# A change to a kernel

A Trainium2 kernel in raw Bass. Each change is traced through the code before it is run; then its result is given, and at the end why.

## The inputs

From the reference program:

~~~python
kernel_name = 'mk_macaron_d1_jaxref_r8_854fd5'
~~~

The reference program's inputs, by name, type and shape:

~~~text
L0_attn_x: float32 [8, 512, 128]
L0_attn_w_qkv: float32 [128, 192]
L0_attn_w_o: float32 [128, 128]
L0_ffn_w_gate: float32 [352, 128]
L0_ffn_w_up: float32 [352, 128]
L0_ffn_w_down: float32 [128, 352]
~~~

## The kernel

This version passes the check below. Parts that the changes do not touch are left out, as marked.

~~~python
import concourse.bass as bass
from concourse import mybir
from contextlib import ExitStack
def macaron_block(nc, x_in, w_qkv, w_o, w_gate, w_up, w_down, rope, out):
    F32, F32R, U32, I32 = mybir.dt.float32, mybir.dt.float32r, mybir.dt.uint32, mybir.dt.int32
    ALU = mybir.AluOpType
    ACT = mybir.ActivationFunctionType
    AX = mybir.AxisListType.X
    P = 128
    NB, T, D = x_in.shape
    NT = T // P
    FF = w_gate.shape[0]
    HD, G = 8, 4
    H = w_o.shape[0] // HD
    J = H // G
    HK = H + G
    QKV = w_qkv.shape[1]
    FC = -(-FF // P)
    FP = FC * P
    LAST = FF - (FC - 1) * P
    BLK = 16
    XB, HB = T // BLK * D // P, FF // BLK
    ROWS = 4 * HD
    ATT_SCALE = float(HD) ** -0.5
    UP = 2.0 ** 22
    FLOOR = 1.5 * UP
    MAGIC = 1597463007.0
    FIRST, END = -2, NB
    LOOP = (2, NB - 2)
    def has(it):
        inner = not isinstance(it, int)
        return {
            "p1": inner or it <= NB - 3, "q": inner or -1 <= it <= NB - 2, "a": inner or 0 <= it < NB,
            "o": inner or it >= 1, "f2": inner or it >= 2, "v": inner or 0 <= it < NB,
        }
    def linear(it, at):
        if isinstance(it, int):
            return at(it)
        step = at(LOOP[0] + 1) - at(LOOP[0])
        assert all(at(n + 1) - at(n) == step for n in range(LOOP[0], LOOP[1]))
        return it * step + (at(LOOP[0]) - LOOP[0] * step)
# ... lines 42 to 73 stand in the diff
    def wait_apart(eng, sem, value, passed):
        eng.wait_ge(sem, value)
        if not isinstance(value, int):
            eng.sem_inc(passed, 1)
# ... lines 78 to 83 left out
    with ExitStack() as ctx:
        def sb(name, cols, dt=F32):
            return ctx.enter_context(nc.sbuf_tensor(name, [P, cols], dt))
        def sem(name):
            return ctx.enter_context(nc.semaphore(name))
# ... lines 89 to 92 left out
        rope_sb = sb("rope_sb", 2 * NT * HD)
        half = sb("half", NT)
        wqkv_sb = sb("wqkv_sb", QKV)
        wo_sb = sb("wo_sb", D)
        W = 3 * FP
        probs = [sb(f"probs{i}", PCOLS) for i in range(2)]
        wraw, wa, wabs, wt = (probs[1][:, n * W:(n + 1) * W] for n in range(4))
        wq = probs[0][:, 0:W]
        wmax, wscale, winv = (sb(n, W // BLK) for n in ("wmax", "wscale", "winv"))
        wgT, wuT, wdT = sb("wgT", FP), sb("wuT", FP), sb("wdT", FP)
        class Prep:
            def __init__(self, s, quantised=True):
                self.stats, self.mv = sb(s + "stats", NT * 6), sb(s + "mv", NT * 2)
                self.ve, self.rstd = sb(s + "ve", NT), sb(s + "rstd", NT)
                self.xn, self.xT = sb(s + "xn", T), sb(s + "xT", T)
# ... lines 108 to 114 left out
        p1, p2, pq = Prep("p1"), Prep("p2"), Prep("pq", quantised=False)
        th, h, ha, habs, hq = ([sb(f"{n}{i}", FF) for i in range(2)] for n in ("th", "h", "ha", "habs", "hcode"))
        h1, hsum = sb("silu_gate", FF), sb("hsum", FF)
        hmax, hscale, hinv = ([sb(f"{n}{i}", HB) for i in range(2)] for n in ("hmax", "hscale", "hinv"))
        hquant, hT = ([sb(f"{n}{i}", FP) for i in range(2)] for n in ("hquant", "hT"))
        R = HK * NT
        qk, sq, rc, rs, rot = (sb(n, R * HD) for n in ("qk", "sq", "rc", "rs", "rot"))
# ... lines 122 to 126 left out
        kT = sb("kT", T, F32R)
        qT = sb("qT", G * T, F32R)
# ... lines 129 to 131 left out
        rden = sb("rden", NT * J)
        o_tok = sb("o_tok", NT * D)
        oT = sb("oT", T)
        scores = ctx.enter_context(nc.psum_tensor("scores", [P, 2048], F32))
        pv_bank = ctx.enter_context(nc.psum_tensor("pv_bank", [P, 512], F32))
        bank_a = ctx.enter_context(nc.psum_tensor("bank_a", [P, 512], F32))
        bank_b = ctx.enter_context(nc.psum_tensor("bank_b", [P, 512], F32))
        misc_bank = ctx.enter_context(nc.psum_tensor("misc_bank", [P, 512], F32))
        s_x0, s_xrest, s_rope, s_wqkv, s_wo, s_wload, s_stored = sems(
            "x0_loaded x_loaded rope_loaded wqkv_loaded wo_loaded w_loaded stored")
        s_wzero, s_zero, s_ident, s_const = sems("w_zeroed zeroed ident_ready const_ready")
        s_wmax, s_wscale, s_winv, s_wa, s_wabs, s_wt, s_wcode, s_wq, s_wT, s_wevac = sems(
# ... lines 144 to 152 stand in the diff
        s_k = [sem(f"kz_loaded{g}") for g in range(G)]
        s_v, s_score, s_exp, s_mask, s_pv, s_pve, s_rden, s_ox = sems(
            "v_ready scores_ready exp_ready probs_masked pv_done pv_evacuated rden_ready attention_added")
        NEWTON = 14
        xs = lambda b, t, n=1: x[:, bass.ds(b * (NT * D) + t * D, n * D)]
        blocks = lambda ap: ap.rearrange("p (a c) -> p a c", c=BLK)
        spread = lambda ap, n: ap.unsqueeze(2).to_broadcast([P, ap.shape[1], n])
# ... lines 160 to 168 left out
        def _(sp):
# ... lines 170 to 178 left out
            sp.dma_start(wraw[:, 2 * FP:2 * FP + FF], w_down).then_inc(s_wload, 16)
            for n in range(1, NB):
                sp.dma_start(xd[:, n, :, :], xv[:, n, :, :]).then_inc(s_xrest, 16)
            sp.dma_start(rope_sb[:, :], rope).then_inc(s_rope, 16)
            sp.dma_start(wqkv_sb[:, :], w_qkv).then_inc(s_wqkv, 16)
            sp.dma_start(wo_sb[:, :], w_o).then_inc(s_wo, 16)
# ... lines 185 to 191 stand in the diff
                    sp.wait_ge(s_evac, misc(it, "KT"))
                    for g in range(G):
                        if s["a"]:
                            sp.wait_ge(s_score, it * (G * NC) + (g + 1) * NC)
                        for j in range(J):
# ... lines 197 to 203 stand in the diff
            run(sp, body)
        @block.gpsimd
        def _(pool):
            pool.memset(wraw[:, :], 0.0).then_inc(s_wzero, 1)
            pool.memset(ident[:, :], 0.0).then_inc(s_zero, 1)
            pool.wait_ge(s_zero, 1)
            pool.affine_select(out=ident[:, :], in_=ident[:, :], compare_op=ALU.not_equal, fill=1.0, base=0,
                               pattern=[[-1, P]], channel_multiplier=1).then_inc(s_ident, 1)
# ... lines 212 to 220 left out
            def scale_x(p, b):
                pool.wait_ge(p.s_inv, b + 1)
                pool.tensor_tensor(blocks(p.a[:, :]), blocks(p.xn[:, :]), spread(p.inv[:, :], BLK),
                                   ALU.mult).then_inc(p.s_a, 1)
            def quantise_x(p, b):
                pool.wait_ge(p.s_q, b + 1)
                pool.tensor_tensor(blocks(p.xq[:, :]), blocks(p.q[:, :]), spread(p.scale[:, :], BLK),
                                   ALU.mult).then_inc(p.s_xq, 1)
            def scale_h(u):
                n, i = u[0], u[3] % 2
                pool.wait_ge(s_hinv, n + 1)
                pool.tensor_tensor(blocks(ha[i][:, :]), blocks(h[i][:, :]), spread(hinv[i][:, :], BLK),
                                   ALU.mult).then_inc(s_ha, 1)
            def quantise_h(u):
                n, i = u[0], u[3] % 2
                pool.wait_ge(s_hcode, n + 1)
                pool.tensor_tensor(blocks(hquant[i][:, 0:FF]), blocks(hq[i][:, :]), spread(hscale[i][:, :], BLK),
                                   ALU.mult).then_inc(s_hq, 1)
            def mask(it, g, kt):
                wait_apart(pool, s_exp, it * (G * NC) + g * NC + READY[kt], s_pool_passed)
                pr = probs[g % 2][:, poff[kt]:poff[kt] + J * width[kt]].rearrange("p (j n) -> p j n", j=J)[:, :, 0:P]
                pool.affine_select(out=pr, in_=pr, compare_op=ALU.is_ge, fill=0.0, base=0,
# ... lines 243 to 293 stand in the diff
            act.wait_ge(s_wa, 1)
            act.activation(wabs[:, :], wa[:, :], ACT.Abs, scale=UP).then_inc(s_wabs, 1)
            for n, (bank, dst) in enumerate(((bank_a, wgT), (bank_b, wuT), (misc_bank, wdT))):
                act.wait_ge(s_wT, n + 1)
                act.activation(dst[:, :], bank[:, 0:FP], ACT.Copy).then_inc(s_wevac, 1)
            def abs_h(u):
                n, i = u[0], u[3] % 2
                act.wait_ge(s_ha, n + 1)
# ... lines 302 to 308 stand in the diff
                act.wait_ge(s_hT, n + 1)
                act.activation(hT[i][:, :], bank_a[:, 0:FP], ACT.Copy).then_inc(s_hTe, 1)
            def abs_x(p, b):
                act.wait_ge(p.s_a, b + 1)
                act.activation(p.abs[:, :], p.a[:, :], ACT.Abs, scale=UP).then_inc(p.s_abs, 1)
            def evac(it, name, dst):
                act.wait_ge(s_filled, misc(it, name))
                act.activation(dst, misc_bank[:, :], ACT.Copy).then_inc(s_evac, 1)
            def exps(it, n):
                g, (kt, j0, nj, step) = n // NC, CHUNKS[n % NC]
                act.wait_ge(s_score, it * (G * NC) + n + 1)
                wait(act, s_pv, it * (G * NT) + (g - 2) * NT + kt + 1)
                src = scores[:, (n % 2) * 1024:(n % 2) * 1024 + nj * step].rearrange("p (j n) -> p j n", j=nj)[:, :, 0:width[kt]]
                at = poff[kt] + j0 * width[kt]
                dst = probs[g % 2][:, at:at + nj * width[kt]].rearrange("p (j n) -> p j n", j=nj)
                act.activation(dst, src, ACT.Exp, scale=ATT_SCALE).then_inc(s_exp, 1)
            def evac_pv(it, g):
                act.wait_ge(s_pv, it * (G * NT) + (g + 1) * NT)
                act.activation(pv_sb[g % 2][:, :], pv_bank[:, :], ACT.Copy).then_inc(s_pve, 1)
            def evac_qkv(it, half_):
                act.wait_ge(s_filled, misc(it, f"QKV{half_}"))
                wait(act, s_v, it + 1)
                n = NT // 2
                src = misc_bank[:, 0:n * QKV].rearrange("p (t c) -> p t c", t=n)
                act.activation(qk[:, :].rearrange("p (t c) -> p t c", t=NT)[:, n * half_:n * half_ + n, :],
# ... lines 334 to 442 stand in the diff
                dve.scalar_tensor_tensor(out=xs(b, t), in0=bank_b[:, 0:D], scalar=0.25, in1=xs(b, t), op0=ALU.mult,
                                         op1=ALU.add).then_inc(s_x, 1)
            def norm_pv(it, b, g):
                dve.wait_ge(s_filled, misc(it, f"PVT{g}"))
                src = misc_bank[:, :].rearrange("p (n c) -> p n c", c=32)
# ... lines 448 to 491 stand in the diff
                inv = rinv[:, :].rearrange("p (t h) -> p t h", t=NT)
                for dst, lo, n in ((qn, 0, H), (kn, H, G)):
# ... lines 494 to 559 stand in the diff
        def _(pe):
            pe.wait_ge(s_ident, 1)
            pe.wait_ge(s_wq, 1)
            for n, bank in enumerate((bank_a, bank_b, misc_bank)):
                for c in range(FC):
                    ins = pe.transpose(bank[:, c * P:(c + 1) * P], wq[:, n * FP + c * P:n * FP + (c + 1) * P], ident[:, :])
                ins.then_inc(s_wT, 1)
            pe.wait_ge(s_wevac, FC)
# ... lines 568 to 581 stand in the diff
                if after:
                    pe.wait_ge(s_gread, n + 2)
                for c in range(FC):
                    ins = pe.transpose(bank_a[:, c * P:(c + 1) * P], hquant[i][:, c * P:(c + 1) * P], ident[:, :])
                ins.then_inc(s_hT, 1)
            def down(u, after):
# ... lines 588 to 591 left out
                for c in range(FC):
                    rows = P if c < FC - 1 else LAST
                    ins = pe.matmul(bank_b[:, 0:D], hT[i][0:rows, c * P:(c + 1) * P], wdT[0:rows, c * P:(c + 1) * P],
                                    start=c == 0, stop=c == FC - 1)
                ins.then_inc(s_down, 1)
            def score(it, n):
# ... lines 598 to 603 stand in the diff
                    head = J * g + j0 + m
                    ins = pe.matmul(scores[:, at:at + width[kt]], kz[:, head * T + kt * P:head * T + (kt + 1) * P],
                                    qT[:, g * T + kt * P:(g + 1) * T], start=True, stop=True, skip_group_check=True)
                ins.then_inc(s_score, 1)
            def pv(it, g, kt):
# ... lines 609 to 619 left out
            def misc_transposes(it, name, source):
                begin_misc(it, name)
                for t in range(NT):
                    ins = pe.transpose(misc_bank[:, t * P:(t + 1) * P], source(t), ident[:, :])
                ins.then_inc(s_filled, 1)
            def tiles(buf):
                return lambda t: buf[:, t * P:(t + 1) * P]
            def pv_tokens(it, b, g):
                pe.wait_ge(s_pve, b * G + g + 1)
                misc_transposes(it, f"PVT{g}", tiles(pv_sb[g % 2]))
            def q_source(g):
                at = lambda t: (t * H + J * g) * ROWS
# ... lines 632 to 719 stand in the diff
    import numpy as np
    half = head // 2
    inv = (1.0 / np.float32(theta) ** (np.arange(half, dtype=np.float32) / np.float32(half))).astype(np.float32)
    ang = np.arange(tokens, dtype=np.float32)[:, None] * inv[None, :]
# ... lines 724 to 743 left out
~~~

## The check

Each version is built for the chip and then run in the instruction-level simulator with its race detector on. The run must end, and the outputs must be finite and agree with the reference within bounds. A version can fail by a data race, a semaphore race, a deadlock, NaN or inf, wrong values, a read of memory that it has not written, or a refusal by the build. The simulator fills memory that was never written with NaN and refuses most reads of bytes that still belong to an earlier tile. The race detector takes semaphore waits and drains, with what follows from them, as order. Queue order serves between TensorE's matmuls and transposes, except in the row-tile case below; on another engine it does not order a compute instruction's write after an earlier compute instruction's read, whatever the distance. It also counts as data races, when nothing orders them, two engines on one PSUM bank and 32-partition quadrant, reads included; two matmuls from different row tiles of one tiling mode into one bank and quadrant; and two Pool instructions in which different Q7 cores both read or both write the same 16 partitions, the cores being counted from each operand's start partition. A wait on an engine's compute instruction covers its earlier compute instructions. Most reads of SBUF or PSUM bytes last written under another tensor's name are refused, padding included.

## Change 1, to the kernel above

~~~diff
--- before.py
+++ after.py
@@ -42,32 +42,33 @@
     def unit_slots(it):
         s, slots = has(it), {}
         if s["f2"]:
-            slots |= {0: (2, it - 2, 2), 1: (2, it - 2, 3)}
+            slots |= {t: (2, it - 2, t) for t in range(NT)}
         if s["p1"]:
-            slots |= {2 + t: (1, it + 2, t) for t in range(NT)}
-        if s["o"]:
-            slots |= {6: (2, it - 1, 0), 7: (2, it - 1, 1)}
+            slots |= {NT + t: (1, it + 2, t) for t in range(NT)}
         if isinstance(it, int) and it == END:
-            slots |= {8: (2, it - 1, 2), 9: (2, it - 1, 3)}
+            slots |= {NT + t: (2, it - 1, t) for t in range(NT)}
         return slots
     def units(it):
         first = linear(it, lambda n: sum(len(unit_slots(m)) for m in range(FIRST, n)))
         found = {k: (first + n, *u) for n, (k, u) in enumerate(sorted(unit_slots(it).items()))}
         if isinstance(it, int) and it < LOOP[0]:
             return found, None
-        return found, (first - 1, 2, it - 2, 1)
+        if isinstance(it, int) and it > NB - 2:
+            return found, (first - 1, 2, it - 3, NT - 1)
+        return found, (first - 1, 1, it + 1, NT - 1)
     def ends_units(it):
         return isinstance(it, int) and (it < 1 or it == END)
     def misc_order(it):
         s = has(it)
-        return ((["PVT3"] if s["o"] else []) + (["OT"] if s["o"] else []) + (["X1T"] if s["p1"] else [])
-                + (["O"] if s["o"] else []) + (["PVT0"] if s["a"] else []) + (["XQT"] if s["q"] else [])
-                + (["QKV0", "QKV1"] if s["q"] else []) + (["PVT1"] if s["a"] else [])
-                + (["X2T"] if s["o"] else []) + (["PVT2"] if s["a"] else [])
-                + (["KT", "QT0", "QT1", "QT2", "QT3"] if s["q"] else []))
+        a, o, q, p = s["a"], s["o"], s["q"], s["p1"]
+        return [name for there, name in (
+            (a, "QT3"), (o, "PVT2"), (o, "PVT3"), (o, "OT"), (q, "XQT"), (o, "O"), (q, "QKV0"), (q, "QKV1"),
+            (p, "X1T"), (a, "PVT0"), (a, "PVT1"), (o, "X2T"), (q, "KT"), (q, "QT0"), (q, "QT1"), (q, "QT2")) if there]
     def misc(it, name):
         base = linear(it, lambda n: sum(len(misc_order(m)) for m in range(FIRST, n)))
         return base + misc_order(it).index(name) + 1
+    def misc_before(it, name):
+        return misc(it - 1, name) if isinstance(it, int) else misc(it, name) - len(misc_order(it))
     def wait(eng, sem, value):
         if not isinstance(value, int) or value > 0:
             eng.wait_ge(sem, value)
@@ -144,9 +145,9 @@
             "w_max w_scale w_inv w_scaled w_abs w_sum w_code w_quantised w_transposed w_evacuated")
         s_filled, s_evac = sems("misc_filled misc_evacuated")
         s_pool_passed, s_dve_passed = sems("pool_passed dve_passed")
-        (s_gu, s_th, s_gread, s_uread, s_hmax, s_hscale, s_hinv, s_ha, s_habs, s_hsum, s_hcode, s_hq, s_hT, s_hTe,
+        (s_gate, s_up, s_th, s_gread, s_uread, s_hmax, s_hscale, s_hinv, s_ha, s_habs, s_hsum, s_hcode, s_hq, s_hT, s_hTe,
          s_down, s_x) = sems(
-            "gate_up_ready tanh_ready gate_read h_ready h_max h_scale h_inv h_scaled h_abs h_sum h_code h_quantised "
+            "gate_ready up_ready tanh_ready gate_read h_ready h_max h_scale h_inv h_scaled h_abs h_sum h_code h_quantised "
             "h_transposed hT_evacuated down_ready x_updated")
         s_ss, s_sq, s_nrm, s_rinv, s_rc, s_rs, s_rot, s_rn, s_hi, s_lo = sems(
             "qk_sumsq qk_squared newton qk_inv rope_cos rope_sin rotated qk_normed parts_high parts_low")
@@ -185,7 +186,7 @@
             def body(it):
                 s, (mine, _) = has(it), units(it)
                 if s["f2"]:
-                    sp.wait_ge(s_x, mine[1][0] + 1)
+                    sp.wait_ge(s_x, mine[NT - 1][0] + 1)
                     sp.dma_start(out[bass.ds(it - 2, 1), :, :].rearrange("b (t p) d -> p (b t) d", p=P),
                                  xs(it - 2, 0, NT).rearrange("p (t d) -> p t d", d=D)).then_inc(s_stored, 16)
                 if s["q"]:
@@ -197,7 +198,7 @@
                             sp.dma_start(kz[ROWS * j:ROWS * (j + 1), (J * g + j) * T:(J * g + j + 1) * T].bitcast(F32),
                                          kT[ROWS * g:ROWS * (g + 1), :].bitcast(F32)).then_inc(s_k[g], 16)
                 if isinstance(it, int) and it == END:
-                    sp.wait_ge(s_x, mine[9][0] + 1)
+                    sp.wait_ge(s_x, mine[2 * NT - 1][0] + 1)
                     sp.dma_start(out[NB - 1, :, :].rearrange("(t p) d -> p t d", p=P),
                                  xs(NB - 1, 0, NT).rearrange("p (t d) -> p t d", d=D)).then_inc(s_stored, 16)
                     sp.wait_ge(s_stored, 16 * NB)
@@ -243,51 +244,60 @@
                                    pattern=[[0, J], [1, P]], channel_multiplier=-1).then_inc(s_mask, 1)
             def body(it):
                 s, (mine, prev) = has(it), units(it)
-                for k in range(10):
+                for k in range(8):
                     u = mine.get(k)
                     if u and prev:
                         quantise_h(prev)
-                    if k == 0 and s["v"]:
-                        wait_apart(pool, s_evac, misc(it - 1, "QKV1") if isinstance(it, int) else misc(it, "QKV1") - len(misc_order(it)),
-                                   s_pool_passed)
+                    if s["a"] and k == 1:
+                        wait_apart(pool, s_evac, misc_before(it, "QKV1"), s_pool_passed)
                         if s["o"]:
                             wait_apart(pool, s_pv, it * (G * NT), s_pool_passed)
                         pool.tensor_copy(v_sb[:, :].rearrange("p (n r) -> p n r", r=32)[:, :, 0:HD],
                                          v_next[:, :].rearrange("p (n c) -> p n c", c=HD)).then_inc(s_v, 1)
-                    if s["a"] and k < 8:
-                        for kt in ((0,) if k % 2 == 0 else (1, 2, 3)):
-                            mask(it, k // 2, kt)
-                    if u:
-                        scale_h(u)
-                        prev = u
+                    if s["a"] and k % 2:
+                        mask(it, k // 2, 1)
+                    if k == 1 and s["p1"]:
+                        scale_x(p1, it + 2)
+                    if k == 2 and s["p1"]:
+                        quantise_x(p1, it + 2)
+                    if k == 4 and s["o"]:
+                        scale_x(p2, it - 1)
+                    if k == 5 and s["o"]:
+                        quantise_x(p2, it - 1)
                     if k == 0 and s["p1"]:
                         rstd(p1, it + 2)
-                        scale_x(p1, it + 2)
-                    if k == 1 and s["p1"]:
-                        quantise_x(p1, it + 2)
                     if k == 1 and s["q"]:
                         rstd(pq, it + 1)
                     if k == 3 and s["o"]:
                         rstd(p2, it - 1)
-                        scale_x(p2, it - 1)
-                    if k == 4 and s["o"]:
-                        quantise_x(p2, it - 1)
+                    if u:
+                        scale_h(u)
+                        prev = u
+                    if s["a"]:
+                        for kt in ((2, 3) if k % 2 else (0,)):
+                            mask(it, k // 2, kt)
                     if k == 4 and s["q"]:
-                        rope_products(it)
+                        rope_cosines(it)
+                    if k == 5 and s["q"]:
+                        rope_sines(it)
                 if ends_units(it):
                     quantise_h(prev)
-            def rope_products(it):
+            four = lambda ap: ap.rearrange("p (t h c) -> p t h c", t=NT, c=HD)
+            def table(n, lo, w):
+                t = rope_sb[:, n * NT * HD:(n + 1) * NT * HD].rearrange("p (t c) -> p t c", c=HD)[:, :, lo:lo + w]
+                return t.unsqueeze(2).to_broadcast([P, NT, HK, w])
+            def rope_cosines(it):
                 pool.wait_ge(s_rope, 16)
                 pool.wait_ge(s_evac, misc(it, "QKV1"))
-                def table(n, lo, w):
-                    t = rope_sb[:, n * NT * HD:(n + 1) * NT * HD].rearrange("p (t c) -> p t c", c=HD)[:, :, lo:lo + w]
-                    return t.unsqueeze(2).to_broadcast([P, NT, HK, w])
-                four = lambda ap: ap.rearrange("p (t h c) -> p t h c", t=NT, c=HD)
                 pool.tensor_tensor(four(rc[:, :]), four(qk[:, :]), table(0, 0, HD), ALU.mult).then_inc(s_rc, 1)
+            def rope_sines(it):
+                b = it + 1
                 for lo in (0, HD // 2):
                     hi = HD // 2 - lo
                     pool.tensor_tensor(four(rs[:, :])[:, :, :, lo:lo + HD // 2], four(qk[:, :])[:, :, :, hi:hi + HD // 2],
                                        table(1, lo, HD // 2), ALU.mult).then_inc(s_rs, 1)
+                pool.wait_ge(s_rs, 2 * b + 2)
+                pool.tensor_tensor(rot[:, :], rc[:, :], rs[:, :], ALU.add).then_inc(s_rot, 1)
             run(pool, body)
         @block.scalar
         def _(act):
@@ -302,7 +312,7 @@
                 act.activation(habs[i][:, :], ha[i][:, :], ACT.Abs, scale=UP).then_inc(s_habs, 1)
             def tanh(u):
                 n, i = u[0], u[3] % 2
-                act.wait_ge(s_gu, n + 1)
+                act.wait_ge(s_gate, n + 1)
                 act.activation(th[i][:, :], bank_a[:, 0:FF], ACT.Tanh, scale=0.5).then_inc(s_th, 1)
             def evac_hT(u):
                 n, i = u[0], u[3] % 2
@@ -334,109 +344,138 @@
                                src[:, :, 0:HK * HD], ACT.Copy)
                 act.activation(v_next[:, :].rearrange("p (t c) -> p t c", t=NT)[:, n * half_:n * half_ + n, :],
                                src[:, :, HK * HD:QKV], ACT.Copy).then_inc(s_evac, 1)
+            def square_qk(it):
+                act.wait_ge(s_evac, misc(it, "QKV1"))
+                act.activation(sq[:, :], qk[:, :], ACT.Square).then_inc(s_sq, 1)
+            def evac_kT(it):
+                for g in range(G):
+                    wait(act, s_k[g], (it + 1) * (16 * J))
+                evac(it, "KT", kT[:, :])
+            def evac_qT(it, g):
+                evac(it, f"QT{g}", qT[:, g * T:(g + 1) * T])
             def body(it):
                 s, (mine, prev) = has(it), units(it)
-                for k in range(10):
+                for k in range(8):
                     u = mine.get(k)
                     if u and prev:
                         abs_h(prev)
                     if u:
                         tanh(u)
-                    if s["a"] and k < 8:
+                    if k == 2 and s["o"]:
+                        evac(it, "OT", oT[:, :])
+                    if k == 3 and s["q"]:
+                        evac_qkv(it, 0)
+                    if k == 7 and s["q"]:
+                        evac_kT(it)
+                    if s["a"]:
                         exps(it, 3 * k)
-                        exps(it, 3 * k + 1)
-                    if k in (2, 4, 6) and s["a"]:
-                        evac_pv(it, k // 2 - 1)
-                    if k == 0 and s["o"]:
-                        evac_pv(it - 1, G - 1)
-                    if u and prev:
-                        evac_hT(prev)
-                    if s["a"] and k < 8:
-                        exps(it, 3 * k + 2)
-                    if u:
-                        prev = u
-                    if k == 0 and s["p1"]:
-                        abs_x(p1, it + 2)
-                    if k == 1 and s["o"]:
-                        evac(it, "OT", oT[:, :])
-                    if k == 1 and s["p1"]:
-                        evac(it, "X1T", p1.xT[:, :])
                     if k == 2 and s["q"]:
                         evac(it, "XQT", pq.xT[:, :])
                     if k == 3 and s["q"]:
-                        evac_qkv(it, 0)
                         evac_qkv(it, 1)
-                        act.wait_ge(s_evac, misc(it, "QKV1"))
-                        act.activation(sq[:, :], qk[:, :], ACT.Square).then_inc(s_sq, 1)
-                    if k == 3 and s["o"]:
+                        square_qk(it)
+                    if k == 6 and s["o"]:
+                        evac(it, "X2T", p2.xT[:, :])
+                    if k == 7 and s["q"]:
+                        evac_qT(it, 0)
+                    if u and prev:
+                        evac_hT(prev)
+                    if s["a"]:
+                        exps(it, 3 * k + 1)
+                    if k == 0 and s["a"]:
+                        evac_qT(it, 3)
+                    if k == 1 and s["p1"]:
+                        abs_x(p1, it + 2)
+                    if k == 3 and s["p1"]:
+                        evac(it, "X1T", p1.xT[:, :])
+                    if k == 4 and s["o"]:
                         abs_x(p2, it - 1)
-                    if k == 5 and s["o"]:
-                        evac(it, "X2T", p2.xT[:, :])
-                    if k == 6 and s["q"]:
-                        for g in range(G):
-                            wait(act, s_k[g], (it + 1) * (16 * J))
-                        evac(it, "KT", kT[:, :])
-                        evac(it, "QT0", qT[:, 0:T])
-                        evac(it, "QT1", qT[:, T:2 * T])
                     if k == 7 and s["q"]:
-                        evac(it, "QT2", qT[:, 2 * T:3 * T])
-                        evac(it, "QT3", qT[:, 3 * T:4 * T])
+                        evac_qT(it, 1)
+                    if s["a"]:
+                        exps(it, 3 * k + 2)
+                    if k == 0 and s["o"]:
+                        evac_pv(it - 1, G - 1)
+                    if k in (2, 4, 6) and s["a"]:
+                        evac_pv(it, k // 2 - 1)
+                    if u:
+                        prev = u
+                if s["q"]:
+                    evac_qT(it, 2)
                 if ends_units(it):
                     abs_h(prev)
                     evac_hT(prev)
             run(act, body)
         @block.vector
         def _(dve):
-            def layer_norm(p, b):
+            def stats(p, b):
                 for t in range(NT):
                     dve.bn_stats(p.stats[:, 6 * t:6 * t + 6], xs(b, t)).then_inc(p.s_stats, 1)
+                    yield
                 wait_apart(dve, p.s_stats, b * NT + NT, s_dve_passed)
                 for t in range(NT):
                     dve.bn_aggr(p.mv[:, 2 * t:2 * t + 2], p.stats[:, 6 * t:6 * t + 6]).then_inc(p.s_mv, 1)
+                yield
                 dve.wait_ge(p.s_mv, b * NT + NT)
                 dve.tensor_scalar(p.ve[:, :].unsqueeze(2), p.mv[:, :].rearrange("p (t c) -> p t c", c=2)[:, :, 1:2],
                                   1e-5, None, ALU.add).then_inc(p.s_ve, 1)
+                yield
+            def normalise(p, b):
                 dve.wait_ge(p.s_rstd, b + 1)
                 for t in range(NT):
                     dve.tensor_scalar(p.xn[:, t * D:t * D + D], xs(b, t), p.mv[:, 2 * t:2 * t + 1], p.rstd[:, t:t + 1],
                                       ALU.subtract, ALU.mult).then_inc(p.s_xn, 1)
             def block_scales(src, mx, scale, inv, s_max, s_scale, s_inv, n, floor):
                 dve.tensor_reduce(mx, blocks(src), axis=AX, op=ALU.max, apply_absolute_value=True).then_inc(s_max, 1)
+                yield
                 dve.wait_ge(s_max, n)
                 dve.tensor_scalar(scale, mx, 1.0 / 6.0, floor, ALU.mult, ALU.max).then_inc(s_scale, 1)
+                yield
                 dve.wait_ge(s_scale, n)
                 dve.reciprocal(inv, scale).then_inc(s_inv, 1)
+                yield
             def codes(a, ab, t, q, s_abs, s_t, s_q, n):
                 dve.wait_ge(s_abs, n)
                 dve.scalar_tensor_tensor(out=t, in0=ab, scalar=FLOOR, in1=a, op0=ALU.max, op1=ALU.add).then_inc(s_t, 1)
+                yield
                 dve.wait_ge(s_t, n)
                 dve.scalar_tensor_tensor(out=q, in0=ab, scalar=FLOOR, in1=t, op0=ALU.max, op1=ALU.subtract,
                                          reverse1=True).then_inc(s_q, 1)
+                yield
+            def alone(steps):
+                for _ in steps:
+                    pass
+            def together(steps, fill):
+                for _ in steps:
+                    next(fill, None)
             dve.wait_ge(s_wload, 16 * 5)
-            block_scales(wraw[:, :], wmax[:, :], wscale[:, :], winv[:, :], s_wmax, s_wscale, s_winv, 1, 1e-12)
+            alone(block_scales(wraw[:, :], wmax[:, :], wscale[:, :], winv[:, :], s_wmax, s_wscale, s_winv, 1, 1e-12))
             dve.wait_ge(s_winv, 1)
             dve.tensor_tensor(blocks(wa[:, :]), blocks(wraw[:, :]), spread(winv[:, :], BLK), ALU.mult).then_inc(s_wa, 1)
-            codes(wa[:, :], wabs[:, :], wt[:, :], wraw[:, :], s_wabs, s_wt, s_wcode, 1)
+            alone(codes(wa[:, :], wabs[:, :], wt[:, :], wraw[:, :], s_wabs, s_wt, s_wcode, 1))
             dve.wait_ge(s_wcode, 1)
             dve.tensor_tensor(blocks(wq[:, :]), blocks(wraw[:, :]), spread(wscale[:, :], BLK), ALU.mult).then_inc(s_wq, 1)
-            def prep(p, b):
-                layer_norm(p, b)
+            def scales(p, b):
                 dve.wait_ge(p.s_xn, b * NT + NT)
-                block_scales(p.xn[:, :], p.max[:, :], p.scale[:, :], p.inv[:, :], p.s_max, p.s_scale, p.s_inv, b + 1, 1e-12)
-            def prep_codes(p, b):
-                codes(p.a[:, :], p.abs[:, :], p.t[:, :], p.q[:, :], p.s_abs, p.s_t, p.s_q, b + 1)
+                yield from block_scales(p.xn[:, :], p.max[:, :], p.scale[:, :], p.inv[:, :], p.s_max, p.s_scale, p.s_inv,
+                                        b + 1, 1e-12)
+            def x_codes(p, b):
+                yield from codes(p.a[:, :], p.abs[:, :], p.t[:, :], p.q[:, :], p.s_abs, p.s_t, p.s_q, b + 1)
             def hidden(u):
                 n, i = u[0], u[3] % 2
                 dve.wait_ge(s_th, n + 1)
                 dve.scalar_tensor_tensor(out=h1[:, :], in0=th[i][:, :], scalar=1.0, in1=bank_a[:, 0:FF], op0=ALU.add,
                                          op1=ALU.mult).then_inc(s_gread, 1)
+                yield
+                dve.wait_ge(s_up, n + 1)
                 dve.wait_ge(s_gread, n + 1)
                 dve.tensor_tensor(h[i][:, :], h1[:, :], bank_b[:, 0:FF], ALU.mult).then_inc(s_uread, 1)
+                yield
                 dve.wait_ge(s_uread, n + 1)
-                block_scales(h[i][:, :], hmax[i][:, :], hscale[i][:, :], hinv[i][:, :], s_hmax, s_hscale, s_hinv, n + 1, 2e-12)
+                yield from block_scales(h[i][:, :], hmax[i][:, :], hscale[i][:, :], hinv[i][:, :], s_hmax, s_hscale, s_hinv, n + 1, 2e-12)
             def hidden_codes(u):
                 n, i = u[0], u[3] % 2
-                codes(ha[i][:, :], habs[i][:, :], hsum[:, :], hq[i][:, :], s_habs, s_hsum, s_hcode, n + 1)
+                yield from codes(ha[i][:, :], habs[i][:, :], hsum[:, :], hq[i][:, :], s_habs, s_hsum, s_hcode, n + 1)
             def add_ffn(u):
                 n, _, b, t = u
                 dve.wait_ge(s_down, n + 1)
@@ -448,44 +487,51 @@
                 dve.reciprocal(rden[:, :].unsqueeze(2), src[:, :, HD:HD + 1]).then_inc(s_rden, 1)
                 dve.wait_ge(s_rden, b * G + g + 1)
                 dst = o_tok[:, :].rearrange("p (t c) -> p t c", t=NT)[:, :, g * J * HD:(g + 1) * J * HD]
-                for t in range(NT):
-                    ins = dve.tensor_tensor(dst[:, t, :].rearrange("p (j c) -> p j c", c=HD), src[:, J * t:J * t + J, 0:HD],
-                                            spread(rden[:, J * t:J * t + J], HD), ALU.mult)
-                ins.then_inc(s_evac, 1)
+                dve.tensor_tensor(dst.rearrange("p t (j c) -> p t j c", c=HD),
+                                  src.rearrange("p (t j) c -> p t j c", j=J)[:, :, :, 0:HD],
+                                  rden[:, :].rearrange("p (t j) -> p t j", j=J).unsqueeze(3).to_broadcast([P, NT, J, HD]),
+                                  ALU.mult).then_inc(s_evac, 1)
             def l2_norms(b):
                 base = b * NEWTON
                 dve.wait_ge(s_sq, b + 1)
                 dve.tensor_reduce(ss[:, :], sq[:, :].rearrange("p (n c) -> p n c", c=HD), axis=AX,
                                   op=ALU.add).then_inc(s_ss, 1)
+                yield
                 dve.wait_ge(s_ss, b + 1)
-                n = 0
                 dve.tensor_scalar(sv[:, :], ss[:, :], 1e-35, None, ALU.max).then_inc(s_nrm, 1)
+                yield
                 dve.wait_ge(s_nrm, base + 1)
                 dve.tensor_scalar(y[:, :].bitcast(U32), sv[:, :].bitcast(U32), 1, None,
                                   ALU.logical_shift_right).then_inc(s_nrm, 1)
+                yield
                 dve.wait_ge(s_nrm, base + 2)
                 dve.tensor_scalar(y[:, :].bitcast(I32), y[:, :].bitcast(I32), -1.0, MAGIC, ALU.mult,
                                   ALU.add).then_inc(s_nrm, 1)
+                yield
                 for n in range(3):
                     dve.wait_ge(s_nrm, base + 3 * n + 3)
                     dve.tensor_tensor(yy[:, :], y[:, :], y[:, :], ALU.mult).then_inc(s_nrm, 1)
+                    yield
                     dve.wait_ge(s_nrm, base + 3 * n + 4)
                     dve.scalar_tensor_tensor(out=yy[:, :], in0=yy[:, :], scalar=-0.5, in1=sv[:, :], op0=ALU.mult,
                                              op1=ALU.mult).then_inc(s_nrm, 1)
+                    yield
                     dve.wait_ge(s_nrm, base + 3 * n + 5)
                     dve.scalar_tensor_tensor(out=y[:, :], in0=yy[:, :], scalar=1.5, in1=y[:, :], op0=ALU.add,
                                              op1=ALU.mult).then_inc(s_nrm, 1)
+                    yield
+                yield
                 dve.wait_ge(s_nrm, base + 12)
                 dve.tensor_tensor(nrm[:, :], ss[:, :], y[:, :], ALU.mult).then_inc(s_nrm, 1)
+                yield
                 dve.wait_ge(s_nrm, base + 13)
                 dve.tensor_scalar(nrm[:, :], nrm[:, :], 1e-10, None, ALU.add).then_inc(s_nrm, 1)
+                yield
                 dve.wait_ge(s_nrm, base + NEWTON)
                 dve.reciprocal(rinv[:, :], nrm[:, :]).then_inc(s_rinv, 1)
+                yield
             def qk_parts(it):
                 b = it + 1
-                dve.wait_ge(s_rc, b + 1)
-                dve.wait_ge(s_rs, 2 * b + 2)
-                dve.tensor_tensor(rot[:, :], rc[:, :], rs[:, :], ALU.add).then_inc(s_rot, 1)
                 dve.wait_ge(s_rot, b + 1)
                 dve.wait_ge(s_rinv, b + 1)
                 heads = rot[:, :].rearrange("p (t h c) -> p t h c", t=NT, c=HD)
@@ -494,66 +540,86 @@
                     dve.tensor_tensor(dst[:, :].rearrange("p (t h c) -> p t h c", t=NT, c=HD), heads[:, :, lo:lo + n, :],
                                       inv[:, :, lo:lo + n].unsqueeze(3).to_broadcast([P, NT, n, HD]),
                                       ALU.mult).then_inc(s_rn, 1)
+                    yield
                 dve.wait_ge(s_rn, 2 * b + 2)
                 twice = lambda ap: ap.rearrange("p (n c) -> p n c", c=HD).unsqueeze(2).to_broadcast([P, ap.shape[1] // HD, 2, HD])
                 qp = qparts[:, :].rearrange("p (n r s c) -> p n r s c", r=2, s=2, c=HD)
                 kp = kparts[:, :].rearrange("p (n s r c) -> p n s r c", s=2, r=2, c=HD)
                 qh, ql, kh, kl = qp[:, :, :, 0, :], qp[:, :, :, 1, :], kp[:, :, 0, :, :], kp[:, :, 1, :, :]
                 dve.tensor_copy(qh, twice(qn[:, :])).then_inc(s_hi, 1)
+                yield
                 dve.tensor_copy(kh, twice(kn[:, :])).then_inc(s_hi, 1)
+                yield
                 dve.wait_ge(s_hi, 2 * b + 2)
                 dve.tensor_tensor(ql, twice(qn[:, :]), qh.bitcast(F32), ALU.subtract).then_inc(s_lo, 1)
+                yield
                 dve.tensor_tensor(kl, twice(kn[:, :]), kh.bitcast(F32), ALU.subtract).then_inc(s_lo, 1)
+                yield
             def add_attention(it):
                 dve.wait_ge(s_filled, misc(it, "O"))
                 dve.tensor_tensor(xs(it - 1, 0, NT), misc_bank[:, :], xs(it - 1, 0, NT), ALU.add).then_inc(s_evac, 1)
             def body(it):
                 s, (mine, prev) = has(it), units(it)
-                for k in range(10):
+                nothing = iter(())
+                norms = l2_norms(it + 1) if s["q"] else nothing
+                for k in range(8):
                     u = mine.get(k)
-                    if u and prev:
-                        hidden_codes(prev)
-                    if u:
-                        hidden(u)
+                    fill = nothing
                     if k == 0 and s["p1"]:
                         if isinstance(it, int) and it == FIRST:
                             dve.wait_ge(s_x0, 16)
                         else:
-                            dve.wait_ge(s_xrest, 16 * (NB - 1))
-                        prep(p1, it + 2)
-                    if k == 1 and s["p1"]:
-                        prep_codes(p1, it + 2)
-                    if k == 0 and s["o"]:
-                        norm_pv(it, it - 1, G - 1)
-                    if k in (2, 4, 6) and s["a"]:
-                        if k == 2 and s["o"]:
-                            add_attention(it)
-                        norm_pv(it, it, k // 2 - 1)
-                    elif k == 2 and s["o"]:
-                        add_attention(it)
+                            wait_apart(dve, s_xrest, 16 * (NB - 1), s_dve_passed)
+                        fill = stats(p1, it + 2)
                     if k == 1 and s["q"]:
                         wait_apart(dve, s_x, x1_done(it), s_dve_passed)
-                        layer_norm(pq, it + 1)
+                        fill = stats(pq, it + 1)
+                    if k == 2 and s["p1"]:
+                        fill = x_codes(p1, it + 2)
                     if k == 3 and s["o"]:
                         wait_apart(dve, s_evac, misc(it, "O"), s_dve_passed)
-                        prep(p2, it - 1)
-                    if k == 4 and s["o"]:
-                        prep_codes(p2, it - 1)
-                    if k == 4 and s["q"]:
-                        l2_norms(it + 1)
-                    if k == 5 and s["q"]:
-                        qk_parts(it)
+                        fill = stats(p2, it - 1)
+                    if k in (4, 5) and s["q"]:
+                        fill = norms
+                    if k == 6 and s["q"]:
+                        fill = qk_parts(it)
+                    if u and prev:
+                        together(hidden_codes(prev), fill)
+                    if u:
+                        together(hidden(u), fill)
+                    if k != 4:
+                        alone(fill)
+                    if k == 0 and s["o"]:
+                        norm_pv(it, it - 1, 2)
+                    if k == 0 and s["p1"]:
+                        normalise(p1, it + 2)
+                        alone(scales(p1, it + 2))
+                    if k == 1 and s["o"]:
+                        norm_pv(it, it - 1, 3)
+                    if k == 1 and s["q"]:
+                        normalise(pq, it + 1)
+                    if k == 2 and s["o"]:
+                        add_attention(it)
+                    if k == 3 and s["o"]:
+                        normalise(p2, it - 1)
+                        alone(scales(p2, it - 1))
+                    if k == 4 and s["a"]:
+                        norm_pv(it, it, 0)
+                    if k == 5 and s["a"]:
+                        norm_pv(it, it, 1)
+                    if k == 5 and s["o"]:
+                        alone(x_codes(p2, it - 1))
                     if u and prev:
                         add_ffn(prev)
                     if u:
                         prev = u
                 if ends_units(it):
-                    hidden_codes(prev)
+                    alone(hidden_codes(prev))
                     add_ffn(prev)
             def x1_done(it):
                 def at(n):
                     first = sum(len(unit_slots(m)) for m in range(FIRST, n - 1))
-                    return first + sorted(unit_slots(n - 1)).index(2 + NT - 1) + 1
+                    return first + sorted(unit_slots(n - 1)).index(2 * NT - 1) + 1
                 return linear(it, at)
             run(dve, body)
         @block.tensor
@@ -568,14 +634,16 @@
             pe.wait_ge(s_const, 5)
             def begin_misc(it, name):
                 wait(pe, s_evac, misc(it, name) - 1)
-            def gate_up(u, nth):
+            def gate(u, nth):
                 n, stage, b, t = u
-                p = (p1, p2)[stage - 1]
                 wait(pe, *((s_hTe, n), (s_gread, n), (s_hTe, n - 1))[nth])
-                pe.matmul(bank_a[:, 0:FF], p.xT[:, t * P:(t + 1) * P], wgT[:, 0:FF], start=True, stop=True)
+                pe.matmul(bank_a[:, 0:FF], (p1, p2)[stage - 1].xT[:, t * P:(t + 1) * P], wgT[:, 0:FF], start=True,
+                          stop=True).then_inc(s_gate, 1)
+            def up(u, nth):
+                n, stage, b, t = u
                 wait(pe, *((s_x, n), (s_uread, n), (s_x, n - 1))[nth])
-                pe.matmul(bank_b[:, 0:FF], p.xT[:, t * P:(t + 1) * P], wuT[:, 0:FF], start=True,
-                          stop=True).then_inc(s_gu, 1)
+                pe.matmul(bank_b[:, 0:FF], (p1, p2)[stage - 1].xT[:, t * P:(t + 1) * P], wuT[:, 0:FF], start=True,
+                          stop=True).then_inc(s_up, 1)
             def transpose_h(u, after):
                 n, i = u[0], u[3] % 2
                 pe.wait_ge(s_hq, n + 1)
@@ -598,6 +666,7 @@
                 g, (kt, j0, nj, step) = n // NC, CHUNKS[n % NC]
                 wait(pe, s_exp, it * (G * NC) + n - 1)
                 if n % NC == 0:
+                    pe.wait_ge(s_evac, misc(it, "QT3") if g == G - 1 else misc_before(it, f"QT{g}"))
                     pe.wait_ge(s_k[g], (it + 1) * (16 * J))
                 for m in range(nj):
                     at = (n % 2) * 1024 + m * step
@@ -632,88 +701,102 @@
                 return lambda t: qparts[:, at(t):at(t) + J * ROWS].bitcast(F32)
             def k_source(t):
                 return kparts[:, t * G * ROWS:(t + 1) * G * ROWS].bitcast(F32)
+            def output_product(it):
+                begin_misc(it, "O")
+                pe.wait_ge(s_wo, 16)
+                for t in range(NT):
+                    ins = pe.matmul(misc_bank[:, t * D:(t + 1) * D], oT[:, t * P:(t + 1) * P], wo_sb[:, :],
+                                    start=True, stop=True, skip_group_check=True)
+                ins.then_inc(s_filled, 1)
+            def qkv_product(it, part):
+                begin_misc(it, f"QKV{part}")
+                pe.wait_ge(s_wqkv, 16)
+                for n in range(NT // 2):
+                    t = part * (NT // 2) + n
+                    ins = pe.matmul(misc_bank[:, n * QKV:(n + 1) * QKV], pq.xT[:, t * P:(t + 1) * P],
+                                    wqkv_sb[:, :], start=True, stop=True, skip_group_check=True)
+                ins.then_inc(s_filled, 1)
+            def work(it, s, k, place):
+                at = (k, place)
+                if at == (0, 1) and s["a"]:
+                    misc_transposes(it, "QT3", q_source(3))
+                if at == (0, 2) and s["o"]:
+                    pv_tokens(it, it - 1, 2)
+                if at == (1, 0) and s["o"]:
+                    pv_tokens(it, it - 1, 3)
+                if at == (1, 2) and s["o"]:
+                    misc_transposes(it, "OT", tiles(o_tok))
+                if at == (2, 0) and s["q"]:
+                    pe.wait_ge(pq.s_xn, (it + 2) * NT)
+                    misc_transposes(it, "XQT", tiles(pq.xn))
+                if at == (2, 1) and s["o"]:
+                    output_product(it)
+                if at == (2, 2) and s["q"]:
+                    qkv_product(it, 0)
+                if at == (3, 0) and s["q"]:
+                    qkv_product(it, 1)
+                if at == (3, 1) and s["p1"]:
+                    pe.wait_ge(p1.s_xq, it + 3)
+                    misc_transposes(it, "X1T", tiles(p1.xq))
+                if at == (4, 1) and s["a"]:
+                    pv_tokens(it, it, 0)
+                if at == (5, 0) and s["a"]:
+                    pv_tokens(it, it, 1)
+                if at == (6, 0) and s["o"]:
+                    pe.wait_ge(p2.s_xq, it)
+                    misc_transposes(it, "X2T", tiles(p2.xq))
+                if at == (6, 2) and s["q"]:
+                    pe.wait_ge(s_lo, 2 * (it + 1) + 2)
+                    misc_transposes(it, "KT", k_source)
+                if k == 7 and s["q"]:
+                    misc_transposes(it, f"QT{place}", q_source(place))
             def body(it):
                 s, (mine, prev) = has(it), units(it)
                 nth = 2 if prev else 0
-                for k in range(10):
+                for k in range(8):
                     u = mine.get(k)
-                    attends = s["a"] and k < 8
                     g = k // 2
+                    if k == 0 and s["f2"]:
+                        pe.wait_ge(s_evac, misc_before(it, "X2T"))
+                    if k == NT and s["p1"]:
+                        pe.wait_ge(s_evac, misc(it, "X1T"))
+                    if k == NT and isinstance(it, int) and it == END:
+                        pe.wait_ge(s_evac, misc(it, "X2T"))
                     if u:
-                        gate_up(u, nth)
+                        gate(u, nth)
+                    if s["a"]:
+                        score(it, 3 * k)
+                    if u:
+                        up(u, nth)
                         nth = min(nth + 1, 2)
-                    if attends:
-                        score(it, 3 * k)
                     if k == 0 and s["o"]:
                         pv(it - 1, G - 1, 2)
-                        pv(it - 1, G - 1, 3)
-                    if attends and k in (2, 4, 6):
+                    elif k in (2, 4, 6) and s["a"]:
                         pv(it, g - 1, 2)
-                        pv(it, g - 1, 3)
-                    if attends:
-                        score(it, 3 * k + 1)
-                        if k % 2:
-                            pv(it, g, 0)
+                    elif k % 2 and s["a"]:
+                        pv(it, g, 0)
+                    work(it, s, k, 0)
                     if u and prev:
                         transpose_h(prev, True)
-                    if attends:
+                    if s["a"]:
+                        score(it, 3 * k + 1)
+                    if k == 0 and s["o"]:
+                        pv(it - 1, G - 1, 3)
+                    elif k in (2, 4, 6) and s["a"]:
+                        pv(it, g - 1, 3)
+                    elif k % 2 and s["a"]:
+                        pv(it, g, 1)
+                    work(it, s, k, 1)
+                    if s["a"]:
                         score(it, 3 * k + 2)
-                        if k % 2:
-                            pv(it, g, 1)
                     if u and prev:
                         down(prev, True)
                     if u:
                         prev = u
-                    if k == 0 and s["o"]:
-                        pv_tokens(it, it - 1, G - 1)
-                    if k == 1 and s["o"]:
-                        pe.wait_ge(s_evac, misc(it, "PVT3"))
-                        misc_transposes(it, "OT", tiles(o_tok))
-                    if k == 1 and s["p1"]:
-                        pe.wait_ge(p1.s_xq, it + 3)
-                        misc_transposes(it, "X1T", tiles(p1.xq))
-                    if k == 1 and s["p1"]:
-                        pe.wait_ge(s_evac, misc(it, "X1T"))
-                    if k == 2 and s["o"]:
-                        begin_misc(it, "O")
-                        pe.wait_ge(s_wo, 16)
-                        for t in range(NT):
-                            ins = pe.matmul(misc_bank[:, t * D:(t + 1) * D], oT[:, t * P:(t + 1) * P], wo_sb[:, :],
-                                            start=True, stop=True, skip_group_check=True)
-                        ins.then_inc(s_filled, 1)
-                    if k in (2, 4, 6) and s["a"]:
-                        pv_tokens(it, it, g - 1)
-                    if k == 2 and s["q"]:
-                        pe.wait_ge(pq.s_xn, (it + 2) * NT)
-                        misc_transposes(it, "XQT", tiles(pq.xn))
-                    if k == 3 and s["q"]:
-                        pe.wait_ge(s_wqkv, 16)
-                        for half_ in range(2):
-                            begin_misc(it, f"QKV{half_}")
-                            for n in range(NT // 2):
-                                t = half_ * (NT // 2) + n
-                                ins = pe.matmul(misc_bank[:, n * QKV:(n + 1) * QKV], pq.xT[:, t * P:(t + 1) * P],
-                                                wqkv_sb[:, :], start=True, stop=True, skip_group_check=True)
-                            ins.then_inc(s_filled, 1)
-                    if k == 5 and s["o"]:
-                        pe.wait_ge(p2.s_xq, it)
-                        misc_transposes(it, "X2T", tiles(p2.xq))
-                        pe.wait_ge(s_evac, misc(it, "X2T"))
-                    if k == 6 and s["q"]:
-                        pe.wait_ge(s_lo, 2 * (it + 1) + 2)
-                        misc_transposes(it, "KT", k_source)
-                        misc_transposes(it, "QT0", q_source(0))
-                        misc_transposes(it, "QT1", q_source(1))
-                    if k == 7 and s["q"]:
-                        misc_transposes(it, "QT2", q_source(2))
-                        misc_transposes(it, "QT3", q_source(3))
-                    if k == 7 and s["q"]:
-                        pass
+                    work(it, s, k, 2)
                 if ends_units(it):
                     transpose_h(prev, False)
                     down(prev, False)
-                if s["q"]:
-                    pe.wait_ge(s_evac, misc(it, "QT3"))
             run(pe, body)
 _INS = ["L0_attn_x", "L0_attn_w_qkv", "L0_attn_w_o", "L0_ffn_w_gate", "L0_ffn_w_up", "L0_ffn_w_down"]
 def _rope_table(tokens, head, theta=10000.0):
~~~

### Trace

1. Hunks in order.
   - `unit_slots`: f2 on slots 0..NT-1, p1 on NT..2NT-1, END's last units on NT..2NT-1.
   - `units`: new `prev` tuples. `misc_order`: new order of 16 fills of `misc_bank`. `misc_before`: the count one trip earlier.
   - `s_gu` is split into `s_gate` and `s_up`.
   - SP: indices `mine[NT - 1]` and `mine[2 * NT - 1]`.
   - Pool: places move, eight steps, `rot` is now added on Pool.
   - ACT: evacuations move; `evac_kT`, `evac_qT`, `square_qk`.
   - DVE: generators interleaved by `together`; `norm_pv` becomes one 4-D instruction; places move.
   - PE: `gate`/`up` split, `work(it, s, k, place)`, new waits on `s_evac` at k == 0 and k == NT, trailing `QT3` wait gone.

2. Slots. `misc_bank` has 512 columns and is filled by NT tiles of P, and the old slots 2+t were followed by 6, so NT = 4. Trips -2, -1, 0 and 1 hold p1 in slots 4..7. Trips 2..NB-3 hold eight units. Trips NB-2 and NB-1 hold f2 in slots 0..3. END holds (2, NB-2, t) in 0..3 and (2, NB-1, t) in 4..7.

3. Do the `prev` tuples name the real last unit? Trip 2: `(first - 1, 1, it + 1, NT - 1)` is block 3, and trip 1's slot 7 is block 1+2 = 3. Trip NB-2: block NB-1, which is trip NB-3's p1. Trips NB-1 and END: `it - 3`, that is NB-4 and NB-3, the f2 blocks of the trips before. All agree, and t parity alternates across the seams.

4. `x1_done` and `linear`. at(2) = 12 + 3 + 1 = 16, at(3) = 16 + 7 + 1 = 24, at(4) = 32. The step is 8, so the assertion holds. The unit it names is retired by `add_ffn(prev)` at DVE k = 0, before the wait at k = 1.

5. Does PE fill `misc_bank` in `misc_order`? PE order: (0,1) QT3, (0,2) PVT2, (1,0) PVT3, (1,2) OT, (2,0) XQT, (2,1) O, (2,2) QKV0, (3,0) QKV1, (3,1) X1T, (4,1) PVT0, (5,0) PVT1, (6,0) X2T, (6,2) KT, (7,0..2) QT0..2. That is the list. `misc_before` subtracts 16 in the loop, and trip 1 also has 16 entries, so trip 2 is right. Integer calls use names present one trip earlier: X2T for f2 (trip ≥ 1), QKV1 and QT for a (trip ≥ -1).

6. Middle trip, score inputs. Is QT3's late evacuation safe? `qT[:, 3T:4T]` is last read by the previous trip's scores 18..23. PE issues QT3 after them and ACT waits on `s_filled`. Group 3's score waits for `misc(it, "QT3")`, evacuated by ACT at k = 0. `qparts` is rewritten at DVE k = 6 after `s_rot`, whose Pool chain starts at the wait on this trip's QKV1, later in the misc chain than QT3. Ordered.

7. `pv_sb`. PVT2 reads `pv_sb[0]` at (0,2); the next write is `evac_pv(it, 0)` after `s_pv` of PE's k = 2 work. PVT3 reads `pv_sb[1]` at (1,0); the next write follows k = 4. PE queue order and the wait on `s_pv` close both.

8. `rot` on Pool. Its inputs are closed by `pool.wait_ge(s_rs, 2 * b + 2)`, which covers the earlier `rc`. DVE reads after `s_rot`. `norms` runs partly at k = 4 and is drained by `alone(fill)` at k = 5, so `s_rinv` precedes `qk_parts` at k = 6.

9. p1 path in a middle trip. ACT evacuates X1T at k = 3, and PE waits at k = NT with `pe.wait_ge(s_evac, misc(it, "X1T"))`. The transposes were issued at (3,1), earlier on the same queue, so this wait can be met.

10. p2 path in a middle trip. X2T is filled at (6,0) and evacuated by ACT at k = 6. Its block it-1 is used by the next trip's f2 units at k = 0..3, behind `misc_before(it, "X2T")`. Those four units are past when k = 6 overwrites `p2.xT`.

11. END, it = NB. Is X2T ready for units 4..7, which belong to block NB-1? `misc_order(NB)` is PVT2, PVT3, OT, O, X2T, since a, q and p1 are false. PE's k loop reaches `if k == NT and isinstance(it, int) and it == END: pe.wait_ge(s_evac, misc(it, "X2T"))` at k = 4.

12. Who raises `s_evac` to that value? With B the count after trip NB-1, the wait wants B + 5. PVT2, PVT3, OT and O give at most B + 4. The fifth increment comes from ACT's `if k == 6 and s["o"]: evac(it, "X2T", p2.xT[:, :])`, which waits for `s_filled` at X2T. That fill is issued only by PE, in `if at == (6, 0) and s["o"]:`. This branch has no END form, and `work` at k = 4 or 5 offers only PVT0 and PVT1, off because `s["a"]` is false.

13. Does anything let PE get past? PE's instruction stream is in order: the wait at k = 4 precedes the k = 6 transposes on the same queue, so they are never issued. The Trainium skill's PSUM page grants only LDWEIGHTS a pull-ahead past running matmuls; matmuls, and so transposes, keep program order. ACT meanwhile stops at k = 4, in `tanh` of unit 4, waiting for `s_gate`, which PE raises only after this wait. DVE's `hidden` of unit 4 stops behind `s_th`, so its k = 5 codes for p2 are not issued either. The cycle is closed on every schedule.

14. Is END reached as an integer with these slots? SP's printed test `isinstance(it, int) and it == END` uses `mine[2 * NT - 1]` in the same body form, and `linear` treats loop trips as non-integers. `run` is left out, but the printed code marks END as a Python integer trip.

15. Remaining places. `gate` waits by nth (third form `s_hTe`, n-1) and `transpose_h` waits `s_gread` at n+2, so `bank_a` passes in turn. `hidden` now waits `s_up` before reading `bank_b`. The 4-D `norm_pv` has one PSUM tensor input and an SBUF broadcast, so the one-PSUM-input rule holds. Part of `pv` and `down` is left out and not judged.

16. Weighing. The earlier trips show no unordered access in the printed lines. The END trip has PE waiting at k = 4 for an evacuation whose fill it issues itself at k = 6, certain on every schedule. The forecast is a deadlock in the last trip.

Verdict before the run: it deadlocks (chance of passing: 3 in 100).

### Result

The version deadlocked.

~~~text
DeadlockException: Deadlock detected!
simulate(): machine quiescent with 32 timeline(s) still parked — deadlock:
  core 0 I-1546: parked on SemWait { wait: SyncWait { sync_type: semaphore, id: 188, ant_name: Some("scores_ready"), wait_mode: sem_ge_imm, wait_value: Some(169), wait_reg: None }, receive_overhead_ns: 4 }
  core 0 I-189: parked on SemWait { wait: SyncWait { sync_type: semaphore, id: 172, ant_name: Some("x_updated"), wait_mode: sem_ge_imm, wait_value: Some(52), wait_reg: None }, receive_overhead_ns: 0 }
  core 0 I-2981: parked on SemWait { wait: SyncWait { sync_type: semaphore, id: 157, ant_name: Some("up_ready"), wait_mode: sem_ge_imm, wait_value: Some(53), wait_reg: None }, receive_overhead_ns: 11 }
  core 0 I-4889: parked on SemWait { wait: SyncWait { sync_type: semaphore, id: 183, ant_name: Some("kz_loaded0"), wait_mode: sem_ge_imm, wait_value: Some(512), wait_reg: None }, receive_overhead_ns: 29 }
[cut]
~~~

## Trying a fix

The message, cut after four waits, stops one trip before the END stall of step 12. With NB = 8, J = 4 and 24 scores a trip, `kz_loaded0` 512 is PE before score 0 of trip 7; `scores_ready` 169 is ACT waiting for that score; `up_ready` 53 is DVE in `hidden` of unit 52; `x_updated` 52 is SP in trip 6, waiting on unit 51 before issuing that trip's `kz` loads. Trip 6 has no slots 4 to 7, so unit 51 retires after `hidden` of unit 52: a cycle. The index `mine[NT - 1]` and the new slots set it off. The loads must precede the store wait; no load needs the store. Step 12's stall is the same slip: END's last units must follow X2T, so slots 7 to 10 keep every preparation place.

~~~diff
--- before.py
+++ after.py
@@ -47,5 +47,5 @@
             slots |= {NT + t: (1, it + 2, t) for t in range(NT)}
         if isinstance(it, int) and it == END:
-            slots |= {NT + t: (2, it - 1, t) for t in range(NT)}
+            slots |= {2 * NT - 1 + t: (2, it - 1, t) for t in range(NT)}
         return slots
     def units(it):
@@ -57,4 +57,6 @@
             return found, (first - 1, 2, it - 3, NT - 1)
         return found, (first - 1, 1, it + 1, NT - 1)
+    def places(it):
+        return range(3 * NT - 1 if isinstance(it, int) and it == END else 8)
     def ends_units(it):
         return isinstance(it, int) and (it < 1 or it == END)
@@ -186,8 +188,4 @@
             def body(it):
                 s, (mine, _) = has(it), units(it)
-                if s["f2"]:
-                    sp.wait_ge(s_x, mine[NT - 1][0] + 1)
-                    sp.dma_start(out[bass.ds(it - 2, 1), :, :].rearrange("b (t p) d -> p (b t) d", p=P),
-                                 xs(it - 2, 0, NT).rearrange("p (t d) -> p t d", d=D)).then_inc(s_stored, 16)
                 if s["q"]:
                     sp.wait_ge(s_evac, misc(it, "KT"))
@@ -198,6 +196,10 @@
                             sp.dma_start(kz[ROWS * j:ROWS * (j + 1), (J * g + j) * T:(J * g + j + 1) * T].bitcast(F32),
                                          kT[ROWS * g:ROWS * (g + 1), :].bitcast(F32)).then_inc(s_k[g], 16)
+                if s["f2"]:
+                    sp.wait_ge(s_x, mine[NT - 1][0] + 1)
+                    sp.dma_start(out[bass.ds(it - 2, 1), :, :].rearrange("b (t p) d -> p (b t) d", p=P),
+                                 xs(it - 2, 0, NT).rearrange("p (t d) -> p t d", d=D)).then_inc(s_stored, 16)
                 if isinstance(it, int) and it == END:
-                    sp.wait_ge(s_x, mine[2 * NT - 1][0] + 1)
+                    sp.wait_ge(s_x, mine[3 * NT - 2][0] + 1)
                     sp.dma_start(out[NB - 1, :, :].rearrange("(t p) d -> p t d", p=P),
                                  xs(NB - 1, 0, NT).rearrange("p (t d) -> p t d", d=D)).then_inc(s_stored, 16)
@@ -245,5 +247,5 @@
             def body(it):
                 s, (mine, prev) = has(it), units(it)
-                for k in range(8):
+                for k in places(it):
                     u = mine.get(k)
                     if u and prev:
@@ -356,5 +358,5 @@
             def body(it):
                 s, (mine, prev) = has(it), units(it)
-                for k in range(8):
+                for k in places(it):
                     u = mine.get(k)
                     if u and prev:
@@ -563,5 +565,5 @@
                 nothing = iter(())
                 norms = l2_norms(it + 1) if s["q"] else nothing
-                for k in range(8):
+                for k in places(it):
                     u = mine.get(k)
                     fill = nothing
@@ -754,5 +756,5 @@
                 s, (mine, prev) = has(it), units(it)
                 nth = 2 if prev else 0
-                for k in range(8):
+                for k in places(it):
                     u = mine.get(k)
                     g = k // 2
@@ -761,5 +763,5 @@
                     if k == NT and s["p1"]:
                         pe.wait_ge(s_evac, misc(it, "X1T"))
-                    if k == NT and isinstance(it, int) and it == END:
+                    if k == 2 * NT - 1 and isinstance(it, int) and it == END:
                         pe.wait_ge(s_evac, misc(it, "X2T"))
                     if u:
~~~

SP issues trip 6's loads before waiting for unit 51, so PE can start trip 7. In END, PE fills X2T at k = 6 and ACT evacuates it there, before either meets a unit at k = 7. The eight END units keep their numbers, and the extra places run nothing tied to `a`, `q` or `p1`. The risk is a race or wrong value hidden so far by the deadlock, or a left-out user of the slots; passing is somewhat likelier than not. Chance of passing: 69 in 100.

The patched version passed the check.

The run confirms that the patched version ends with values in bounds; it was not run on a chip. The patch cures both stalls: it moves the `f2` store behind the `kz` copies and delays END's last four units. It gives up the early issue of that store and any block NB-1 unit at END's k = 4 to 6. No run tested the SP hunk or the END hunks alone.

## Why change 1 failed

The deciding rule, from the code, is that each queue runs in program order, so a wait holds back everything issued behind it. Before the change SP waited on `mine[1]`, which in trip NB-2 was retired at slot 6 of the same trip. END's last units stood in slots 8 and 9, behind X2T at k = 5. A chip would hang too: the Trainium skill's hang page lists unsatisfiable semaphore waits as a cause.

The trace in hindsight. The forecast was right, but by a different cause: steps 11 to 13 decided it with the END wait on X2T, whereas the run stopped earlier.
- Step 16, "a deadlock in the last trip": the parked waits lie in trips 6 and 7, and END is trip 8.
- Step 4, "is retired by `add_ffn(prev)` at DVE k = 0": for trips -1, 0 and 1 it is retired under `ends_units` at the end of the trip before.

Step 1 listed SP's `mine[NT - 1]`, and no step followed it through trip 6. The END cycle is real in the code, but the failing run never reached it. The patched version, which has END's last units in slots 7 to 10 and PE's X2T wait at k = 7, passes through END. Step 14 rested partly on the left-out `run`.

To carry over. When units change slots in a software pipeline, find for each wait on a unit's completion the instruction that retires it in the drain trips. Check that nothing queued behind that wait is needed to reach that instruction.
